# A change to a kernel

A Trainium2 kernel in Tile for eight cores. Each change is traced through the code before it is run; then its result is given, and at the end why.

## The inputs

From the reference program:

~~~python
kernel_name = 'mk_adaln_d1_jaxref_r4_cf851a'
_drawn_inputs = setup_float32
def setup_float32(seed: int=0):
    np.random.seed(seed)
    _w = jnp.asarray
    def _L0_attn_setup():
        import jax, jax.numpy as jnp
        import numpy as np
        B, SQ, H = (2, 512, 512)
        NH = 16
        HN = H // NH
        key = jax.random.key(0)
        ks = jax.random.split(key, 6)
        query = jax.random.normal(ks[0], (B, SQ, H), dtype=jnp.float32)
        k_in = jax.random.normal(ks[1], (B, SQ, H), dtype=jnp.float32)
        v_in = jax.random.normal(ks[2], (B, SQ, H), dtype=jnp.float32)
        Wqkv = jax.random.normal(ks[3], (3 * H, H), dtype=jnp.float32) * (1.0 / np.sqrt(H))
        Wproj = jax.random.normal(ks[4], (H, H), dtype=jnp.float32) * (1.0 / np.sqrt(H))
        bproj = jnp.zeros((H,), dtype=jnp.float32)
        return {'query': query, 'key': k_in, 'value': v_in, 'Wqkv': Wqkv, 'Wproj': Wproj, 'bproj': bproj}
    _L0_attn_in = _L0_attn_setup()
    def _L0_ffn_setup():
        import jax, jax.numpy as jnp
        import numpy as np
        B, S, D, H = (4, 512, 512, 2048)
        def fwht(x):
            orig_shape = x.shape
            n = orig_shape[-1]
            x = x.reshape(-1, n)
            h = 1
            while h < n:
                xb = x.reshape(-1, n // (2 * h), 2, h)
                a = xb[:, :, 0, :]
                b = xb[:, :, 1, :]
                x = jnp.stack([a + b, a - b], axis=2).reshape(-1, n)
                h *= 2
            scale = jnp.asarray(1.0 / np.sqrt(n), dtype=x.dtype)
            return (x * scale).reshape(orig_shape)
        key = jax.random.key(0)
        kx, k1, k2, k3 = jax.random.split(key, 4)
        x = jax.random.normal(kx, (B, S, D), dtype=jnp.float32)
        W1 = jax.random.normal(k1, (H, D), dtype=jnp.float32) * (1.0 / np.sqrt(D))
        W2 = jax.random.normal(k2, (D, H), dtype=jnp.float32) * (1.0 / np.sqrt(H))
        W3 = jax.random.normal(k3, (H, D), dtype=jnp.float32) * (1.0 / np.sqrt(D))
        return {'x': x, 'W1': W1, 'W2': W2, 'W3': W3}
    _L0_ffn_in = _L0_ffn_setup()
    _L0_c = _w((lambda *s: np.random.randn(*s).astype(np.float32) * 0.05)(2, 512))
    _L0_wmod = _w((lambda *s: np.random.randn(*s).astype(np.float32) * 0.05)(512, 6 * 512) * 512 ** (-0.5))
    _d = {'L0_attn_query': _L0_attn_in['query'], 'L0_attn_key': _L0_attn_in['key'], 'L0_attn_value': _L0_attn_in['value'], 'L0_attn_Wqkv': _L0_attn_in['Wqkv'], 'L0_attn_Wproj': _L0_attn_in['Wproj'], 'L0_attn_bproj': _L0_attn_in['bproj'], 'L0_ffn_W1': _L0_ffn_in['W1'], 'L0_ffn_W2': _L0_ffn_in['W2'], 'L0_ffn_W3': _L0_ffn_in['W3'], 'L0_c': _L0_c, 'L0_wmod': _L0_wmod}
    _x0 = _d['L0_attn_query']
    _d['L0_attn_query'] = jax.random.normal(jax.random.fold_in(jax.random.key(0), 1), (2, 2048, 512), dtype=_x0.dtype)
    del _x0
    return _d
def setup_float32(seed=0):
    import zlib
    import numpy as np
    out = dict(_drawn_inputs(seed))
    spreads = {'L0_attn_bproj': (0.0, 1.191)}
    factors = {'L0_attn_Wqkv': 3.951, 'L0_attn_Wproj': 3.93}
    for name, (base, spread) in spreads.items():
        noise = np.random.default_rng([zlib.crc32(name.encode()), seed]).standard_normal(out[name].shape)
        drawn = base * np.exp(spread * noise) if base else spread * noise
        out[name] = jnp.asarray(drawn.astype(out[name].dtype))
    for name, factor in factors.items():
        out[name] = (out[name] * factor).astype(out[name].dtype)
    return out
def setup_inputs():
    return {k: jnp.asarray(v).astype(jnp.bfloat16) for k, v in setup_float32(0).items()}
~~~

## The kernel

This version passes the check below.

~~~python
import contextlib
import numpy as np
import ml_dtypes
import concourse.bass as bass
import concourse.tile as tile
from concourse import mybir
BF = mybir.dt.bfloat16
F32 = mybir.dt.float32
AF = mybir.ActivationFunctionType
ALU = mybir.AluOpType
ET = mybir.EngineType
GROUPS = [list(range(8))]
NORM = 1.0 / float(np.sqrt(32.0))
SHIFT = 62.0
EPS = 1e-5
PIECES = [(0, 64), (512, 64), (1024, 64), (1536, 64)]
PIECE_OF = [0, 0, 1, 1, 2, 2, 3, 3]
LAST_QC = (1, 3, 5, 7)
def input_shard_spec():
    eight = ("core_a", "core_b", "hbm")
    return {
        "L0_ffn_W1": (eight, None),
        "L0_ffn_W3": (eight, None),
        "L0_ffn_W2": (eight, None),
        "L0_attn_Wproj": (eight, None),
    }
def _hadamard(n):
    h = np.ones((1, 1), np.float32)
    while h.shape[0] < n:
        h = np.block([[h, h], [h, -h]])
    return h
def kernel(tc, ins, outs):
    nc = tc.nc
    out = outs[0]
    x = ins["L0_attn_query"]
    xf = x[:, :, :].rearrange("b t d -> (b t) d")
    wqkv = ins["L0_attn_Wqkv"]
    wmod = ins["L0_wmod"]
    cin = ins["L0_c"]
    ident_d = nc.inline_tensor(np.eye(128, dtype=np.float32).astype(ml_dtypes.bfloat16), "ident_const")
    had_d = nc.inline_tensor(_hadamard(128).astype(ml_dtypes.bfloat16), "had_const")
    pid = nc.partition_id()
    b_own = pid // 4
    half = (pid // 2) % 2
    par = pid % 2
    with contextlib.ExitStack() as st:
        const = st.enter_context(tc.sbuf_pool(name="const", bufs=1))
        work = st.enter_context(tc.sbuf_pool(name="work", bufs=2))
        ppool = st.enter_context(tc.sbuf_pool(name="ppool", bufs=2))
        psum = st.enter_context(tc.psum_pool(name="psum", bufs=1))
        pv = {}
        spare = {}
        spool = [None, None]
        rot = [["MA", "MB"], 0]
        held = [None]
        def open_phase(name, banks):
            if spool[0] is not None:
                spool[1].close()
            spool[1] = contextlib.ExitStack()
            spool[0] = spool[1].enter_context(tc.psum_pool(name=name, bufs=1))
            rot[0] = banks
            rot[1] = 0
        slow = {}
        last = [None]
        now = [0]
        pending = {}
        def mtile(shape, dtype, name):
            banks = rot[0]
            order = [banks[(rot[1] + i) % len(banks)] for i in range(len(banks))]
            order = [t for t in order if t != held[0]]
            tag = next((t for t in order if slow.get(t, 0) <= now[0]), order[0])
            rot[1] = banks.index(tag) + 1
            last[0] = tag
            slow.pop(tag, None)
            if tag in pending:
                pending.pop(tag)()
            return (psum if tag == "MA" else spool[0]).tile(shape, dtype, name=name, tag=tag)
        def hold():
            held[0] = last[0]
        def release():
            held[0] = None
        st.callback(lambda: spool[1].close())
        score = contextlib.ExitStack()
        st.callback(score.close)
        spsum = score.enter_context(tc.psum_pool(name="psS", bufs=1))
        Sq = [spsum.tile([128, 2, 512], F32, name=f"Sq{i}", tag=f"S{i}") for i in range(2)]
        open_phase("psA", ["MA", "MC"])
        xb = [const.tile([128, 8, 512], BF, name=f"xb{i}", tag="og", bufs=2) for i in range(2)]
        wm = [const.tile([128, 4, 512], BF, name=f"wm{i}", tag="fw", bufs=2) for i in range(2)]
        wmr = const.tile([128, 4, 256], BF, name="wmr")
        call = const.tile([12, 128], BF, name="call")
        ident = const.tile([128, 128], BF, name="ident")
        had = const.tile([128, 128], BF, name="had")
        bp = const.tile([1, 512], BF, name="bp")
        xr = const.tile([128, 4, 512], BF, name="xr")
        def load_x(eng, n0, n):
            eng.dma_start(
                out=xb[n0 // 8][:, n0 % 8 : n0 % 8 + n, :],
                in_=xf[bass.ds(b_own * 2048 + 128 * n0, 128 * n), :].rearrange("(n p) d -> p n d", p=128),
            )
        load_x(nc.sync, 0, 2)
        load_x(nc.scalar, 2, 2)
        nc.gpsimd.dma_start(out=call[0:4, :], in_=cin[bass.ds(b_own, 1), :].rearrange("b (k p) -> (b k) p", p=128))
        nc.gpsimd.dma_start(out=call[4:12, :], in_=cin[:, :].rearrange("b (k p) -> (b k) p", p=128))
        nc.gpsimd.dma_start(out=ident[:], in_=ident_d[:, :])
        for i in range(2):
            nc.scalar.dma_start(
                out=wm[i][:], in_=wmod[:, 512 * i : 512 * i + 512].rearrange("(k p) n -> p k n", p=128)
            )
        WT = const.tile([128, 4, 4, 96], BF, name="WT")
        base = (half * 8 + par) * 96
        for i in range(4):
            nc.sync.dma_start_transpose(out=WT[:, :, i, :], in_=wqkv[bass.ds(base + 192 * i, 96), :])
        load_x(nc.sync, 4, 4)
        load_x(nc.sync, 8, 4)
        load_x(nc.sync, 12, 4)
        mhalf = const.tile([128, 4], F32, name="mhalf")
        nc.vector.memset(mhalf[:], -0.5)
        Vaug = const.tile([128, 16, 4, 33], BF, name="Vaug")
        nc.vector.memset(Vaug[:, :, :, 32:33], 1.0)
        ones = const.tile([1, 128], BF, name="ones")
        nc.vector.memset(ones[:], 1.0)
        warm = const.tile([128, 512], BF, name="warm")
        nc.vector.memset(warm[:], 0.0)
        hT = const.tile([128, 4, 2048], BF, name="hT")
        mv = const.tile([128, 16, 2], F32, name="mv")
        KT = const.tile([128, 2048], BF, name="KT")
        QT = const.tile([128, 2048], BF, name="QT")
        WR = const.tile([128, 4, 3, 128], BF, name="WR")
        sT = const.tile([128, 12], BF, name="sT")
        msc = const.tile([128, 8], F32, name="msc")
        def pe_warm(n):
            wt = psum.tile([128, 512], F32, name="wt", tag="PV")
            for _ in range(n):
                nc.tensor.matmul(wt[:], warm[:, 0:128], warm[:], start=True, stop=True)
        xns = {}
        def ln_chunk(j):
            xc = xb[j // 2][:, 4 * (j % 2) : 4 * (j % 2) + 4, :]
            xn = work.tile([128, 4, 512], BF, name="xn")
            stt = work.tile([128, 4, 6], F32, name="stt")
            ve = work.tile([128, 4], F32, name="ve")
            rs = work.tile([128, 4], F32, name="rs")
            for t in range(4):
                nc.vector.bn_stats(stt[:, t, :], xc[:, t, :])
                nc.vector.bn_aggr(mv[:, 4 * j + t, :], stt[:, t, :])
                yield
            nc.vector.tensor_scalar(ve[:], mv[:, 4 * j : 4 * j + 4, 1], EPS, None, op0=ALU.add)
            nc.gpsimd.tensor_tensor(rs[:], ve[:], mhalf[:], ALU.pow)
            yield
            for t in range(4):
                n = 4 * j + t
                nc.vector.tensor_scalar(
                    xn[:, t, :], xc[:, t, :], mv[:, n, 0:1], rs[:, t : t + 1], op0=ALU.subtract, op1=ALU.mult
                )
                if t % 2:
                    yield
            xns[j] = xn
        def h_chunk(j, engs):
            xn = xns.pop(j)
            for c2 in range(2):
                T = mtile([128, 2, 512], BF, "T")
                for c in range(2):
                    ch = 2 * c2 + c
                    for t in range(4):
                        nc.tensor.transpose(
                            T[:, c, 128 * t : 128 * t + 128], xn[:, t, 128 * ch : 128 * ch + 128], ident[:]
                        )
                    if c == 0:
                        hold()
                        yield ("c", 512)
                release()
                for c in range(2):
                    ch = 2 * c2 + c
                    o = hT[:, ch, 512 * j : 512 * j + 512]
                    if engs[ch] == "a":
                        nc.scalar.activation(
                            out=o, in_=T[:, c, :], func=AF.Identity, scale=msc[:, 4 + ch : 5 + ch], bias=msc[:, ch : ch + 1]
                        )
                    else:
                        nc.vector.tensor_scalar(
                            o, T[:, c, :], msc[:, 4 + ch : 5 + ch], msc[:, ch : ch + 1], op0=ALU.mult, op1=ALU.add
                        )
                yield ("c", 512)
        def mod_own():
            th = const.tile([12, 128], F32, name="th")
            nc.scalar.activation(out=th[:], in_=call[:], func=AF.Tanh, scale=0.5)
            sl = const.tile([12, 128], F32, name="sl")
            slb = const.tile([12, 128], BF, name="slb")
            nc.vector.scalar_tensor_tensor(sl[:], th[:], 1.0, call[:], op0=ALU.add, op1=ALU.mult)
            nc.vector.tensor_scalar(slb[:], sl[:], 0.5, None, op0=ALU.mult)
            yield
            ps_c = mtile([128, 12], BF, "ps_c")
            nc.tensor.transpose(ps_c[:], slb[:], ident[0:12, 0:12])
            nc.vector.tensor_copy(sT[:], ps_c[:])
            yield
            ps_m = mtile([128, 8], F32, "ps_m")
            for m in range(8):
                for k in range(4):
                    nc.tensor.matmul(
                        ps_m[:, m : m + 1],
                        wm[m // 4][:, k, 128 * (m % 4) : 128 * (m % 4) + 128],
                        sT[:, k : k + 1],
                        start=(k == 0),
                        stop=(k == 3),
                    )
            nc.vector.tensor_copy(msc[:, 0:4], ps_m[:, 0:4])
            nc.vector.tensor_scalar(msc[:, 4:8], ps_m[:, 4:8], 1.0, None, op0=ALU.add)
        def reorder_w():
            for t, eng in ((1, nc.scalar), (0, nc.gpsimd), (2, nc.scalar)):
                o = WR[:, :, t, :].rearrange("p c (i d) -> p c i d", i=4)
                i = WT[:, :, :, 32 * t : 32 * t + 32]
                if eng is nc.scalar:
                    eng.copy(o, i)
                else:
                    eng.tensor_copy(o, i)
        W13s = const.tile([128, 2, 4, 256], BF, name="W13s")
        W2s = const.tile([128, 16, 64], BF, name="W2s")
        Wps = const.tile([128, 4, 64], BF, name="Wps")
        W13 = const.tile([128, 8, 2, 4, 256], BF, name="W13")
        W2g = const.tile([128, 8, 16, 64], BF, name="W2g")
        PM = const.tile([128, 8, 512], BF, name="PM")
        pms = const.tile([128, 512], BF, name="pms")
        ga = const.tile([128, 512], F32, name="ga")
        gb = const.tile([128, 512], F32, name="gb")
        cb1 = const.tile([128, 512], F32, name="cb1")
        sb = const.tile([128, 512], F32, name="sb")
        def broadcast(dst, src, pattern="R p f -> S p R f", stream=None):
            with tc.collective(replica_groups=GROUPS, shared_outs=[dst], sems=1, stream=stream) as cc:
                inc = cc.remote_dma_broadcast_einops(dst, src, remote_sem=cc.sems[0], repeat=pattern)
                cc.wait_inc(cc.sems[0], inc, acquire=[dst])
        def weights_load():
            nc.sync.dma_start_transpose(out=W2s[:], in_=ins["L0_ffn_W2"][:, :])
            nc.sync.dma_start_transpose(out=Wps[:], in_=ins["L0_attn_Wproj"][:, :])
            nc.sync.dma_start_transpose(out=W13s[:, 0], in_=ins["L0_ffn_W1"][:, :])
            nc.sync.dma_start_transpose(out=W13s[:, 1], in_=ins["L0_ffn_W3"][:, :])
            nc.sync.dma_start(out=had[:], in_=had_d[:, :])
            nc.sync.dma_start(
                out=wmr[:], in_=wmod[:, bass.ds(pid * 256 + 1024, 256)].rearrange("(k p) n -> p k n", p=128)
            )
            nc.sync.dma_start(out=bp[:], in_=ins["L0_attn_bproj"][:].unsqueeze(0))
            for p, (q0, T) in enumerate(PIECES):
                for b in range(2):
                    nc.sync.dma_start(out=xr[64 * b : 64 * b + T, p, :], in_=x[b, bass.ds(pid * T + q0, T), :])
        W2h = const.tile([128, 16, 64], BF, name="W2h")
        had16 = [None]
        def weights_gp():
            srep = const.tile([128, 4, 2, 64], BF, name="srep")
            seen = const.tile([128, 2], BF, name="seen")
            cur = W2s
            for s in range(4):
                h = 1 << s
                nxt = const.tile([128, 16, 64], BF if s == 3 else F32, name=f"fw{s}", tag="fw", bufs=2)
                cv = cur[:].rearrange("p (a two h) d -> p a two h d", two=2, h=h)
                nv = nxt[:].rearrange("p (a two h) d -> p a two h d", two=2, h=h)
                nc.gpsimd.tensor_tensor(nv[:, :, 0], cv[:, :, 0], cv[:, :, 1], ALU.add)
                yield
                nc.gpsimd.tensor_tensor(nv[:, :, 1], cv[:, :, 0], cv[:, :, 1], ALU.subtract)
                yield
                cur = nxt
                if s == 0:
                    nc.gpsimd.tensor_copy(pms[:, 0:256], Wps[:].rearrange("p a b -> p (a b)"))
                    for w in range(2):
                        nc.gpsimd.tensor_copy(seen[:, w : w + 1], W13s[:, w, 3, 255:256])
                    next(w13)
            had16[0] = (srep, cur)
            for k in range(4):
                nc.gpsimd.tensor_copy(srep[:, k, 0, :], sT[:, 4 + k : 5 + k].to_broadcast([128, 64]))
                nc.gpsimd.tensor_copy(srep[:, k, 1, :], sT[:, 8 + k : 9 + k].to_broadcast([128, 64]))
            yield
        def weights_w13():
            dst = W13[:].rearrange("p r a b c -> p r (a b c)")
            with tc.collective(replica_groups=GROUPS, shared_outs=[dst], sems=1) as cc:
                inc = cc.remote_dma_broadcast_einops(
                    dst, W13s[:].rearrange("p a b c -> p (a b c)"), remote_sem=cc.sems[0], repeat="R p f -> S p R f"
                )
                yield
                cc.wait_inc(cc.sems[0], inc, acquire=[dst])
        def weights_pe():
            srep, cur = had16[0]
            ps_r = mtile([128, 256], F32, "ps_r")
            for k in range(4):
                nc.tensor.matmul(ps_r[:], srep[:, k, :, :], wmr[:, k, :], start=(k == 0), stop=(k == 3))
            nc.vector.tensor_copy(pms[:, 256:512], ps_r[:])
            yield ("c", 1024)
            for hh in range(2):
                ps_h = mtile([128, 8, 64], F32, "ps_h")
                nc.tensor.matmul(ps_h[:], had[:], cur[:, 8 * hh : 8 * hh + 8, :], start=True, stop=True)
                nc.vector.tensor_copy(W2h[:, 8 * hh : 8 * hh + 8, :], ps_h[:])
                yield ("c", 512)
            broadcast(PM[:], pms[:])
            broadcast(W2g[:].rearrange("p r a b -> p r (a b)"), W2h[:].rearrange("p a b -> p (a b)"))
        def weights_post():
            mods = PM[:, :, 256:512].rearrange("p (m h) f -> p m h f", h=2)
            def guard(dst, m):
                sg = work.tile([128, 512], F32, name="sg", tag="tA")
                d = dst[:].rearrange("p (h f) -> p h f", h=2)
                s_ = sg[:].rearrange("p (h f) -> p h f", h=2)
                nc.vector.tensor_scalar(s_, mods[:, m], 0.0, 0.5, op0=ALU.is_ge, op1=ALU.subtract)
                nc.vector.scalar_tensor_tensor(d, mods[:, m], -1.0, mods[:, m], op0=ALU.mult, op1=ALU.max)
                nc.vector.scalar_tensor_tensor(d, d, 0.25, s_, op0=ALU.max, op1=ALU.mult)
            guard(ga, 0)
            guard(gb, 3)
            nc.gpsimd.tensor_copy(sb[:].rearrange("p (h f) -> p h f", h=2), mods[:, 1])
            nc.gpsimd.tensor_scalar(
                cb1[:].rearrange("p (h f) -> p h f", h=2), mods[:, 2], 1.0, None, op0=ALU.add
            )
        def proj_t(t, j, dst):
            for ch in range(4):
                nc.tensor.matmul(
                    dst, WR[:, ch, t, :], hT[:, ch, 512 * j : 512 * j + 512], start=(ch == 0), stop=(ch == 3)
                )
        def proj_steps(t, j, dst):
            hold()
            for ch in range(4):
                nc.tensor.matmul(
                    dst, WR[:, ch, t, :], hT[:, ch, 512 * j : 512 * j + 512], start=(ch == 0), stop=(ch == 3)
                )
                if ch < 3:
                    yield ("c", 512)
            release()
        def k_chunk(j, dst, eng=None):
            proj_t(1, j, dst)
            if eng == "a":
                nc.scalar.copy(KT[:, 512 * j : 512 * j + 512], dst)
            else:
                nc.vector.tensor_copy(KT[:, 512 * j : 512 * j + 512], dst)
        def q_chunk(j, dst, eng=None):
            proj_t(0, j, dst)
            nc.vector.tensor_copy(QT[:, 512 * j : 512 * j + 512], dst)
        def v_chunk(j, dst, eng=None):
            for t in range(4):
                n = 4 * j + t
                for ch in range(4):
                    nc.tensor.matmul(
                        dst[:, 128 * t : 128 * t + 128],
                        hT[:, ch, 128 * n : 128 * n + 128],
                        WR[:, ch, 2, :],
                        start=(ch == 0),
                        stop=(ch == 3),
                    )
            o = Vaug[:, 4 * j : 4 * j + 4, :, 0:32]
            i = dst.rearrange("p (t h d) -> p t h d", t=4, h=4)
            if eng == "a":
                nc.scalar.copy(o, i)
            else:
                nc.vector.tensor_copy(o, i)
        hid = const.tile([128, 16, 128], BF, name="hid")
        units = [
            (qc, ktp, h) for j in range(4) for qc in range(2) for ktp in (2 * j, 2 * j + 1) for h in range(4)
        ]
        units += [(qc, ktp, h) for qc in range(2, 8) for ktp in range(8) for h in range(4)]
        NA = 32
        NG = len(units) // 2
        groups = [units[2 * i : 2 * i + 2] for i in range(NG)]
        rstat = const.tile([128, 2, 8], F32, name="rstat")
        nc.vector.memset(rstat[:], 1.0)
        send = [const.tile([128, 8, 64], BF, name=f"send{J}") for J in range(4)]
        recv = [const.tile([128, 8, 64], BF, name=f"recv{J}") for J in range(4)]
        P_tiles = {}
        fillers = []
        urgent = []
        events = []
        S_tiles = {}
        def emit_qk(gs, nbuf):
            for g in gs:
                i = (g - (NA if nbuf == 3 else 0)) % nbuf
                S_tiles[g] = (spsum if i < 2 else spool[0]).tile([128, 2, 512], F32, name="S", tag=f"S{i}")
            for kk in range(2):
                for g in gs:
                    for u, (qc, ktp, h) in enumerate(groups[g]):
                        kt = 2 * ktp + kk
                        nc.tensor.matmul(
                            S_tiles[g][:, u, 256 * kk : 256 * kk + 256],
                            KT[32 * h : 32 * h + 32, 128 * kt : 128 * kt + 128],
                            QT[32 * h : 32 * h + 32, 256 * qc : 256 * qc + 256],
                            start=True,
                            stop=True,
                        )
        def emit_exp(g):
            P = ppool.tile([128, 2, 512], BF, name="P", bufs=5)
            nc.scalar.activation(out=P[:], in_=S_tiles.pop(g)[:], func=AF.Exp, scale=NORM, bias=-SHIFT)
            P_tiles[g] = P
        def emit_pv(g):
            P = P_tiles.pop(g)
            for u, (qc, ktp, h) in enumerate(groups[g]):
                if ktp == 0 and h == 0:
                    pool, tag = (spool[0], "MB") if qc == 1 else (psum, "PV")
                    bank = pool.tile([128, 512], F32, name="PV", tag=tag)
                    pv[qc] = bank[:, 0:264].rearrange("p (a b d) -> p a b d", a=2, b=4)
                    spare[qc] = bank[:, 264:512]
                for kk in range(2):
                    for qb in range(2):
                        kt = 2 * ktp + kk
                        nc.tensor.matmul(
                            pv[qc][:, qb, h, :],
                            P[:, u, 256 * kk + 128 * qb : 256 * kk + 128 * qb + 128],
                            Vaug[:, kt, h, :],
                            start=(kt == 0 and h == 0 and qb == 0),
                            stop=(kt == 15 and h == 3 and qb == 1),
                            skip_group_check=True,
                        )
                if ktp == 7 and h == 3:
                    finish_pv(qc)
                    events.append((now[0] + (2 if qc < 2 else 3), finish_qc, qc))
                    if qc in LAST_QC:
                        events.append((now[0] + 6, start_ffn, PIECE_OF[qc]))
                    if qc in (2, 4):
                        urgent.append(q_filler(qc // 2 + 1))
        def start_ffn(p):
            urgent.append(ffn_a(p))
            fillers.append(ffn_b(p, now[0]))
        norm_ctx = {}
        bad = const.tile([128, 16], BF, name="bad")
        bads = const.tile([128, 8, 16], BF, name="bads")
        flag = const.tile([1, 1], mybir.dt.int32, name="flag")
        def guard_send():
            nc.vector.tensor_scalar(bad[:, 0:8], rstat[:, 0, :], 1e30, None, op0=ALU.is_gt)
            nc.vector.tensor_scalar(bad[:, 8:16], rstat[:, 1, :], 1e-30, None, op0=ALU.is_lt)
            broadcast(bads[:], bad[:], stream="bad")
        def guard_flag():
            pb = mtile([1, 128], F32, "pb")
            nc.tensor.matmul(
                pb[:], Vaug[:, 0, 0, 32:33], bads[:].rearrange("p r f -> p (r f)"), start=True, stop=True
            )
            fm = work.tile([1, 1], F32, name="fm", bufs=1)
            nc.vector.tensor_reduce(fm[:], pb[:], axis=mybir.AxisListType.X, op=ALU.max)
            nc.vector.tensor_scalar(flag[:], fm[:], 1.0, None, op0=ALU.min)
        def exact_attention(qt):
            ctx = work.tile([128, 4, 32], BF, name="ctxs", tag="ctx")
            for h in range(4):
                r = slice(32 * h, 32 * h + 32)
                S = spool[0].tile([128, 2048], F32, name="SS", tag="SS")
                for c in range(4):
                    nc.tensor.matmul(
                        S[:, 512 * c : 512 * c + 512],
                        QT[r, 128 * qt : 128 * qt + 128],
                        KT[r, 512 * c : 512 * c + 512],
                        start=True,
                        stop=True,
                    )
                mx = work.tile([128, 1], F32, name="mx", bufs=1)
                nc.vector.tensor_reduce(mx[:], S[:], axis=mybir.AxisListType.X, op=ALU.max)
                nb = work.tile([128, 1], F32, name="nb", bufs=1)
                nc.vector.tensor_scalar(nb[:], mx[:], -NORM, None, op0=ALU.mult)
                P = const.tile([128, 2048], BF, name="Ps", tag="og", bufs=2)
                nc.scalar.activation(out=P[:], in_=S[:], func=AF.Exp, scale=NORM, bias=nb[:])
                PT = const.tile([128, 16, 128], BF, name="PTs", tag="og", bufs=2)
                for k2 in range(2):
                    tp = spool[0].tile([128, 8, 128], BF, name="tps", tag="TT")
                    for k in range(8):
                        kt = 8 * k2 + k
                        nc.tensor.transpose(tp[:, k, :], P[:, 128 * kt : 128 * kt + 128], ident[:])
                    nc.vector.tensor_copy(PT[:, 8 * k2 : 8 * k2 + 8, :], tp[:])
                p = psum.tile([128, 33], F32, name="pvs", tag="PV")
                for kt in range(16):
                    nc.tensor.matmul(p[:], PT[:, kt, :], Vaug[:, kt, h, :], start=(kt == 0), stop=(kt == 15))
                rl = work.tile([128, 1], F32, name="rls", bufs=1)
                nc.vector.reciprocal(rl[:], p[:, 32:33])
                nc.vector.tensor_scalar(ctx[:, h, :], p[:, 0:32], rl[:], None, op0=ALU.mult)
            pt = mtile([128, 128], BF, "pts")
            nc.tensor.transpose(pt[:], ctx[:].rearrange("p h d -> p (h d)"), ident[:])
            s0 = 2 * (qt % 4)
            nc.vector.tensor_copy(send[qt // 4][:, s0 : s0 + 2, :].rearrange("p s t -> p (s t)"), pt[:])
        def finish_pv(qc):
            p = pv.pop(qc)
            spare.pop(qc)
            rl = work.tile([128, 8], F32, name="rl")
            nc.vector.reciprocal(rl[:], p[:, :, :, 32].rearrange("p a b -> p (a b)"))
            ctx = work.tile([128, 2, 4, 32], BF, name="ctx")
            nc.vector.tensor_tensor(
                ctx[:].rearrange("p a b d -> p (a b) d"),
                p[:, :, :, 0:32].rearrange("p a b d -> p (a b) d"),
                rl[:].unsqueeze(2).to_broadcast([128, 8, 32]),
                ALU.mult,
            )
            nc.vector.tensor_tensor(rstat[:, 0, :], rstat[:, 0, :], rl[:], ALU.max)
            nc.vector.tensor_tensor(rstat[:, 1, :], rstat[:, 1, :], rl[:], ALU.min)
            norm_ctx[qc] = ctx
        def send_qc(qc):
            ctx = norm_ctx.pop(qc)
            pt = mtile([128, 256], BF, "pt")
            for qb in range(2):
                nc.tensor.transpose(
                    pt[:, 128 * qb : 128 * qb + 128], ctx[:, qb].rearrange("p h d -> p (h d)"), ident[:]
                )
            p = PIECE_OF[qc]
            nc.vector.tensor_copy(
                send[p][:, 4 * (qc % 2) : 4 * (qc % 2) + 4, :].rearrange("p s t -> p (s t)"), pt[:]
            )
            if qc in LAST_QC:
                exchange(p)
            yield ("c", 256)
        def finish_qc(qc):
            urgent.insert(0, send_qc(qc))
        def exchange(p):
            with tc.collective(replica_groups=GROUPS, shared_outs=[recv[p][:]], sems=1) as cc:
                inc = cc.remote_dma_broadcast_einops(
                    recv[p][:], send[p][:], remote_sem=cc.sems[0], rearrange="R p S f -> S p R f"
                )
                cc.wait_inc(cc.sems[0], inc, acquire=[recv[p][:]])
        def dummy(cols):
            if spare:
                w_, start = next(iter(spare.values())), False
            else:
                w_, start = mtile([128, 512], F32, "wd")[:], True
            while cols > 0:
                n = w_.shape[-1]
                nc.tensor.matmul(w_, warm[:, 0:128], warm[:, 0:n], start=start, stop=True, skip_group_check=True)
                cols -= n
        x2s, h2s, ready_at = {}, {}, {}
        sides = []
        posts = []
        direct = [False]
        defer = [False]
        def ffn_a(J):
            t0 = work.tile([128, 512], F32, name="t0", tag="tA")
            x2 = work.tile([128, 512], F32, name="x2", bufs=3)
            nh = 2 if direct[0] else 1
            W, R = 512 // nh, 8 // nh
            for hf in range(nh):
                sl = slice(W * hf, W * hf + W)
                m0 = mtile([128, W], F32, "m0")
                hold()
                for ch in range(4):
                    nc.tensor.matmul(
                        m0[:],
                        recv[J][:, 2 * ch : 2 * ch + 2, :],
                        PM[:, R * hf : R * hf + R, 64 * ch : 64 * ch + 64],
                        start=(ch == 0),
                        stop=False,
                    )
                    yield ("c", W)
                release()
                nc.tensor.matmul(m0[:], ones[:], bp[:, sl], start=False, stop=True)
                nc.vector.tensor_tensor(t0[:, sl], m0[:], ga[:, sl], ALU.mult)
                if hf < nh - 1:
                    yield ("c", W)
            ln = ln2(J, t0, x2)
            next(ln)
            sides.append(ln)
            yield ("stop", W)
        def ln2(J, t0, x2):
            nh = 2 if direct[0] else 1
            sls = [slice(512 // nh * i, 512 // nh * (i + 1)) for i in range(nh)]
            s6 = work.tile([128, 2, 6], F32, name="s6")
            m2 = work.tile([128, 2], F32, name="m2")
            for sl in sls:
                nc.vector.scalar_tensor_tensor(x2[:, sl], t0[:, sl], 2.0, xr[:, J, sl], op0=ALU.mult, op1=ALU.add)
            for i, sl in enumerate(sls):
                nc.vector.bn_stats(s6[:, i, :], x2[:, sl])
            nc.vector.bn_aggr(m2[:], s6[:, 0:nh, :])
            v2 = work.tile([128, 1], F32, name="v2")
            r2 = work.tile([128, 1], F32, name="r2")
            nc.vector.tensor_scalar(v2[:], m2[:, 1:2], EPS, None, op0=ALU.add)
            nc.gpsimd.tensor_tensor(r2[:], v2[:], mhalf[:, 0:1], ALU.pow)
            t1 = work.tile([128, 512], F32, name="t1", tag="tA")
            h2 = work.tile([128, 512], BF, name="h2", bufs=3)
            for sl in sls:
                nc.vector.scalar_tensor_tensor(
                    t1[:, sl], x2[:, sl], m2[:, 0:1], cb1[:, sl], op0=ALU.subtract, op1=ALU.mult
                )
            if nh == 1:
                yield
            for sl in sls:
                nc.vector.scalar_tensor_tensor(h2[:, sl], t1[:, sl], r2[:], sb[:, sl], op0=ALU.mult, op1=ALU.add)
            x2s[J], h2s[J] = x2, h2
            ready_at[J] = now[0]
            yield
        def ffn_b(J, slot):
            yield ("until", slot)
            while not direct[0] and (J not in h2s or now[0] <= ready_at[J] + 2):
                yield ("wait", 1)
            x2, h2 = x2s.pop(J), h2s.pop(J)
            if not direct[0]:
                dummy(1024)
                yield ("c", 1024)
            h2T = work.tile([128, 4, 128], BF, name="h2T")
            nh = 2 if direct[0] else 1
            for hf in range(nh):
                n = 4 // nh
                mt = mtile([128, n, 128], BF, "mt")
                for c in range(n):
                    ch = n * hf + c
                    nc.tensor.transpose(mt[:, c, :], h2[:, 128 * ch : 128 * ch + 128], ident[:])
                if nh == 2 and hf == 0:
                    nc.scalar.copy(h2T[:, 0:n, :], mt[:])
                else:
                    nc.vector.tensor_copy(h2T[:, n * hf : n * hf + n, :], mt[:])
            yield ("c", 512)
            yield ("wait", 1)
            gu = None
            for i in range(8):
                m = mtile([128, 2, 2, 128], F32, "mgu")
                hold()
                for w in range(2):
                    for q in range(2):
                        for ch in range(4):
                            nc.tensor.matmul(
                                m[:, w, q, :],
                                W13[:, i, w, ch, 128 * q : 128 * q + 128],
                                h2T[:, ch, :],
                                start=(ch == 0),
                                stop=(ch == 3),
                            )
                        if w + q < 2:
                            yield ("c", 512)
                release()
                if direct[0] and gu is None:
                    n, gate, up = 2, m[:, 0], m[:, 1]
                else:
                    if gu is None:
                        gu = work.tile([128, 2, 4, 128], F32, name="gu", bufs=2)
                    lo = 2 * (i % 2)
                    nc.vector.tensor_copy(gu[:, :, lo : lo + 2, :], m[:])
                    if i % 2 == 0 and i < 7:
                        yield ("c", 512)
                        continue
                    n, gate, up = 4, gu[:, 0], gu[:, 1]
                    gu = None
                def post(n=n, gate=gate, up=up, o=2 * i + 2 - n):
                    tt = work.tile([128, 4, 128], F32, name="tt", bufs=1)
                    uu = work.tile([128, 4, 128], F32, name="uu", bufs=1)
                    nc.scalar.activation(out=tt[:, 0:n], in_=gate, func=AF.Tanh, scale=0.5)
                    yield
                    nc.vector.scalar_tensor_tensor(uu[:, 0:n], tt[:, 0:n], 1.0, gate, op0=ALU.add, op1=ALU.mult)
                    nc.vector.tensor_tensor(hid[:, o : o + n, :], uu[:, 0:n], up, ALU.mult)
                if direct[0] and not defer[0]:
                    for _ in post():
                        pass
                else:
                    posts.append(post())
                yield ("c", 512)
            t2 = work.tile([128, 512], F32, name="t2", tag="tA")
            ob = work.tile([128, 512], BF, name="ob")
            nh = 2 if J == 3 else 1
            nq = 2
            W = 512 // nh // nq
            R = 8 // nh // nq
            def down(mo, q, os):
                for o in os:
                    nc.tensor.matmul(
                        mo[:], hid[:, o, :], W2g[:, R * q : R * q + R, o, :], start=(o == 0), stop=(o == 15)
                    )
                    if o < 15:
                        yield ("c", W)
            def output(mo, q):
                sl = slice(W * q, W * q + W)
                nc.vector.tensor_tensor(t2[:, sl], mo[:], gb[:, sl], ALU.mult)
                nc.vector.scalar_tensor_tensor(
                    ob[:, sl], t2[:, sl], 1.0 / float(np.sqrt(2048.0)), x2[:, sl], op0=ALU.mult, op1=ALU.add
                )
            yield ("down", 0)
            for hf in range(nh):
                qs = range(hf * nq, hf * nq + nq)
                if direct[0]:
                    mos = {q: mtile([128, W], F32, "mo") for q in qs}
                    for os in (range(14), range(14, 16)):
                        for q in qs:
                            yield from down(mos[q], q, os)
                            if os[-1] == 15:
                                yield ("last" if q == 2 * nh - 1 else "c", W)
                                output(mos[q], q)
                else:
                    for q in qs:
                        mo = mtile([128, W], F32, "mo")
                        hold()
                        yield from down(mo, q, range(16))
                        if q == 2 * nh - 1:
                            yield ("last", 0)
                        output(mo, q)
                        release()
                        if q < 2 * nh - 1:
                            yield ("stop", W)
                sl = slice(W * nq * hf, W * nq * (hf + 1))
                g_ = const.tile([128, 8, W * nq], BF, name="og", tag="og", bufs=2)
                broadcast(g_[:], ob[:, sl], stream=f"out{hf}")
                q0 = PIECES[J][0]
                for b in range(2):
                    (nc.sync if b == 0 or J < 3 else nc.scalar).dma_start(
                        out=out[b, q0 : q0 + 512, sl].rearrange("(R t) d -> t R d", R=8),
                        in_=g_[64 * b : 64 * b + 64, :, :],
                    )
                yield ("stop", W)
        def chunk(j):
            yield from h_chunk(j, "vvvv")
            yield ("wait", 1)
            dst = mtile([128, 512], F32, "mk")
            k_chunk(j, dst[:])
            yield ("c", 2048)
            dst = mtile([128, 512], F32, "mv")
            v_chunk(j, dst[:])
            yield ("c", 2048)
        def q_filler(j):
            dst = mtile([128, 512], F32, "mq")
            yield from proj_steps(0, j, dst[:])
            nc.vector.tensor_copy(QT[:, 512 * j : 512 * j + 512], dst[:])
            yield ("stop", 512)
        with tc.manual_schedule(engines={ET.PE, ET.Activation, ET.DVE, ET.Pool}):
            credit = [0]
            blocked = [0]
            holder = [fillers]
            def drain(gen):
                for _ in gen:
                    pass
            def advance(gens):
                for sd in list(gens):
                    if next(sd, 1) is not None:
                        gens.remove(sd)
            def fill(slot, budget, floor=0, mid=None):
                got = -credit[0]
                if mid is None:
                    advance(sides)
                while got < budget:
                    if mid is not None and got >= budget // 2:
                        mid()
                        mid = None
                        advance(sides)
                    queue = holder[0] if held[0] is not None else (urgent or fillers)
                    holder[0] = queue
                    if not queue or (queue is fillers and slot < blocked[0]):
                        break
                    try:
                        kind, v = next(queue[0])
                    except StopIteration:
                        queue.pop(0)
                        continue
                    if kind == "wait":
                        blocked[0] = slot + v
                    elif kind == "until":
                        blocked[0] = v
                    elif kind == "stop":
                        got += v
                        break
                    else:
                        got += v
                if mid is not None:
                    if got + 128 <= floor // 2 and (spare or held[0] is None):
                        dummy(floor // 2 - got)
                        got = floor // 2
                    mid()
                    advance(sides)
                credit[0] = min(0, budget - got)
                if got + 128 <= floor and (spare or held[0] is None):
                    dummy(floor - got)
            def run_events():
                for e in sorted([e for e in events if e[0] <= now[0]], key=lambda e: e[0]):
                    events.remove(e)
                    e[1](e[2])
            def weave(gen, other):
                for v in gen:
                    for o in other:
                        next(o, None)
                    yield v
                drain(other[0])
            mo_ = mod_own()
            l0 = ln_chunk(0)
            for _ in range(3):
                next(l0)
            next(mo_)
            next(l0)
            next(l0)
            pe_warm(30)
            next(mo_)
            drain(l0)
            drain(mo_)
            reorder_w()
            l1 = ln_chunk(1)
            for i, _ in enumerate(h_chunk(0, "avav")):
                if i % 2:
                    pe_warm(3 * i - 1)
                    next(l1, None)
                    next(l1, None)
            k_chunk(0, mtile([128, 512], F32, "mk")[:], "a")
            q_chunk(0, Sq[0][:, 0, :])
            v_chunk(0, Sq[1][:, 0, :], "a")
            weights_load()
            drain(l1)
            w13 = weights_w13()
            wg = weights_gp()
            cur = None
            for g in range(NA):
                now[0] = g
                if g % 8 == 0:
                    j = g // 8 + 1
                    if j > 1:
                        drain(chunks[0])
                        if chunks[0] in fillers:
                            fillers.remove(chunks[0])
                    if j < 3:
                        chunks = [weave(chunk(j), [ln_chunk(j + 1), wg])]
                        fillers.append(chunks[0])
                    elif j == 3:
                        drain(wg)
                        drain(w13)
                        chunks = [chunk(j)]
                        fillers.append(chunks[0])
                    else:
                        fillers.append(weights_pe())
                        fillers.append(q_filler(1))
                emit_qk([g], 2)
                emit_exp(g)
                if g >= 2:
                    emit_pv(g - 2)
                run_events()
                if g >= 2:
                    fill(g, 1000)
            for f in fillers:
                drain(f)
            fillers.clear()
            for g in (NA, NA + 1):
                now[0] = g
                emit_qk([g], 3)
                emit_pv(g - 2)
            open_phase("psB", ["MA"])
            for g in range(NA, NG + 2, 2):
                now[0] = g
                if g == NA + 4:
                    weights_post()
                if g < NG:
                    if g > NA:
                        emit_qk([g, g + 1], 3)
                    emit_exp(g)
                    ready = list(posts)
                    advance(ready)
                    emit_exp(g + 1)
                    if g == NA + 2:
                        run_events()
                    if g == NA:
                        dummy(1536)
                    else:
                        fill(g, 2048, 1280, run_events)
                    for po in ready:
                        drain(po)
                        posts.remove(po)
                if g > NA:
                    emit_pv(g - 2)
                    emit_pv(g - 1)
            direct[0] = defer[0] = True
            spool[1].close()
            spool[0] = None
            score.close()
            open_phase("psC", ["MA", "X0", "X1", "X2", "X3", "X4", "X5"])
            assert [e[1] for e in sorted(events, key=lambda e: e[0])] == [finish_qc, start_ffn]
            work_left = (v for f in urgent + fillers for v in f)
            def run_left(cols, upto):
                got = 0
                while got < cols:
                    kind, v = next(work_left, ("end", 0))
                    now[0] += 3
                    got += v
                    if kind in (upto, "end"):
                        break
                return got
            for sd in sides:
                drain(sd)
            sides.clear()
            dummy(max(0, 1536 - run_left(1536, "down")))
            for _ in send_qc(7):
                pass
            guard_send()
            for po in posts:
                drain(po)
            posts.clear()
            defer[0] = False
            dummy(max(0, 6000 - run_left(6000, "last")))
            drain(ffn_a(3))
            sides.clear()
            dummy(max(0, 8000 - run_left(8000, "last")))
            fin = ffn_b(3, 0)
            for i, (kind, v) in enumerate(fin):
                now[0] += 3
                if kind == "wait":
                    dummy(1024)
                    run_left(1e9, "end")
                if i == 16:
                    guard_flag()
        spool[1].close()
        spool[0] = None
        unsafe = nc.values_load(flag[0:1, 0:1], min_val=0, max_val=1)
        with tc.If(unsafe == 1):
            open_phase("psD", ["MA", "X0"])
            slow.clear()
            for qt in range(16):
                exact_attention(qt)
                if qt % 4 == 3:
                    exchange(qt // 4)
            for J in range(4):
                for _ in ffn_a(J):
                    pass
                sides.clear()
                for _ in ffn_b(J, 0):
                    now[0] += 3
            spool[1].close()
            spool[1] = contextlib.ExitStack()
~~~

## The check

Each version is built for the chip and then run in the instruction-level simulator with its race detector on. The run must end, and the outputs must be finite and agree with the reference within bounds. A version can fail by a data race, a semaphore race, a deadlock, NaN or inf, wrong values, a read of memory that it has not written, or a refusal by the build. The simulator fills memory that was never written with NaN and refuses most reads of bytes that still belong to an earlier tile. Tile gives a tile its slot at its first write; tiles of one tag take their slots in the order in which the code first writes them, while other ready work may be reordered; a deadlock over slots is found when the kernel is built.

## Change 1, to the kernel above

~~~diff
--- before.py
+++ after.py
@@ -402,10 +402,8 @@
                 if ktp == 7 and h == 3:
                     finish_pv(qc)
                     events.append((now[0] + (2 if qc < 2 else 3), finish_qc, qc))
-                    if qc in LAST_QC:
-                        events.append((now[0] + 6, start_ffn, PIECE_OF[qc]))
-                    if qc in (2, 4):
-                        urgent.append(q_filler(qc // 2 + 1))
+                    if qc == 4:
+                        urgent.append(q_filler(3))
         def start_ffn(p):
             urgent.append(ffn_a(p))
             fillers.append(ffn_b(p, now[0]))
@@ -489,6 +487,7 @@
             )
             if qc in LAST_QC:
                 exchange(p)
+                events.append((now[0] + 4, start_ffn, p))
             yield ("c", 256)
         def finish_qc(qc):
             urgent.insert(0, send_qc(qc))
@@ -633,7 +632,7 @@
             t2 = work.tile([128, 512], F32, name="t2", tag="tA")
             ob = work.tile([128, 512], BF, name="ob")
             nh = 2 if J == 3 else 1
-            nq = 2
+            nq = 4 // nh
             W = 512 // nh // nq
             R = 8 // nh // nq
             def down(mo, q, os):
@@ -650,6 +649,8 @@
                     ob[:, sl], t2[:, sl], 1.0 / float(np.sqrt(2048.0)), x2[:, sl], op0=ALU.mult, op1=ALU.add
                 )
             yield ("down", 0)
+            while posts and not direct[0]:
+                yield ("wait", 1)
             for hf in range(nh):
                 qs = range(hf * nq, hf * nq + nq)
                 if direct[0]:
@@ -698,7 +699,7 @@
         with tc.manual_schedule(engines={ET.PE, ET.Activation, ET.DVE, ET.Pool}):
             credit = [0]
             blocked = [0]
-            holder = [fillers]
+            holder = [None]
             def drain(gen):
                 for _ in gen:
                     pass
@@ -715,14 +716,14 @@
                         mid()
                         mid = None
                         advance(sides)
-                    queue = holder[0] if held[0] is not None else (urgent or fillers)
-                    holder[0] = queue
-                    if not queue or (queue is fillers and slot < blocked[0]):
-                        break
+                    if held[0] is None:
+                        if not urgent and (not fillers or slot < blocked[0]):
+                            break
+                        holder[0] = (urgent or fillers)[0]
                     try:
-                        kind, v = next(queue[0])
+                        kind, v = next(holder[0])
                     except StopIteration:
-                        queue.pop(0)
+                        (urgent if holder[0] in urgent else fillers).remove(holder[0])
                         continue
                     if kind == "wait":
                         blocked[0] = slot + v
@@ -797,6 +798,7 @@
                     else:
                         fillers.append(weights_pe())
                         fillers.append(q_filler(1))
+                        fillers.append(q_filler(2))
                 emit_qk([g], 2)
                 emit_exp(g)
                 if g >= 2:
@@ -840,7 +842,7 @@
             spool[0] = None
             score.close()
             open_phase("psC", ["MA", "X0", "X1", "X2", "X3", "X4", "X5"])
-            assert [e[1] for e in sorted(events, key=lambda e: e[0])] == [finish_qc, start_ffn]
+            assert [e[1] for e in events] == [finish_qc]
             work_left = (v for f in urgent + fillers for v in f)
             def run_left(cols, upto):
                 got = 0
~~~

### Trace

1. Hunks in order.
 - emit_pv: drops the `start_ffn` event and `q_filler(2)`; keeps `q_filler(3)` at qc 4 (QT, events, urgent).
 - send_qc: appends `start_ffn` four ticks after the exchange (recv, PM readers).
 - ffn_b: `nq = 4 // nh`, so for J<3 W=128, R=2 and four `mo` tiles; J=3 keeps nq=2, W=128.
 - ffn_b: a wait on `posts` before the down projection (hid).
 - fill: `holder` now holds a generator, not a list.
 - phase A: `q_filler(2)` joins the fillers (banks MA/MC, QT columns 1024:1536).
 - the assert expects only `finish_qc`.

2. Is QT written in time? Queries qc 4 and 5 read QT 1024:1536 from g=64. The new filler is drained by `for f in fillers: drain(f)` before g=32. hT and WR are complete by then (chunk 3 is drained at g=24). q_filler(3) is queued at g=80, when emit_pv(79) closes qc 4, and qc 6 starts at g=96; step 4 places it.

3. Does the generator holder lose a hold? With `held` set, `next(holder[0])` resumes exactly the generator that holds the bank, even if `send_qc` was inserted at `urgent[0]`. A generator calls `release()` before its end, so StopIteration comes unheld, and `.remove` finds it in one of the two lists. The phase A drain resumes the held filler first. Closed.

4. Phase B by hand (MA the only filler bank, 2048 columns a slot).
 - send_qc(1) runs at g=38, start event 42. ffn_a(0) at 44 and 46; ready_at=46.
 - ffn_b(0): transposes at 50, i=0 at 52, send_qc(2) takes 256 at 54, i=7 ends at 66. At 68 it yields "down", finds the last post in `posts` and waits; the post is drained after that fill.
 - At 70 send_qc(3) runs, then q0. q1, q2, q3 run from 74 to 78; no stop separates them since the stop test is still `q < 2 * nh - 1`.
 - ffn_a(1) at 80 and 82, q_filler(3) at 84, before 96. ffn_b(1): i=0 at 88, i=7 at 102, wait at 104, q0 at 106. start_ffn(2) fires at 106.
 - ffn_a(2) at 108 and 110, then q1..q3 of piece 1 at 112 to 116. ffn_b(2): transposes at 118, i=0..3 at 120..126.

 The wait therefore makes every hid post precede the down matmuls that read it. The last filled slot leaves ffn_b(2) after i=3.

5. Is the new assert true? finish_qc(6) has time 115 and is served at 116. emit_pv(127) at g=128 appends (131, finish_qc, 7), and no fill follows. Events is that single entry. send_qc(7) later appends a start event that nothing consumes; ffn_a(3) and ffn_b(3) are called directly.

6. Tag tA (two slots): t2 of piece 1 is first written at 106 and read until 116, while t0 and t1 of piece 2 are written at 110. Is a third slot needed? t0 is last read by the x2 operation, which precedes t1's first write in ln2, so t1 can take t0's freed slot. Only two are live at once.

7. Could the new wait be skipped with posts pending, since it tests `not direct[0]`? At the switch ffn_b(2) is before i=4. `run_left(1536, "down")` runs three yields of i=4. Then send_qc(7), and the pending post of i=3 is drained. `defer[0] = False` precedes the rest, so i=4..7 post inline. hid is whole before down.

8. Banks in phase C, seven in rotation. Call i=7's bank k; run_left(6000) stops inside i=7 at 6144. `dummy(0)` takes k+1 without a write, and ffn_a(3) takes k+2 and k+3. The second run_left finishes i=7 and its post, then mos take k+4, k+5, k+6, k. It stops at 8064, after output of q0 and within q1. dummy(0) takes k+1, the two `mt` take k+2 and k+3, and dummy(1024) takes k+4, whose mo is already read. Then `run_left(1e9, "end")` finishes q1..q3. No live bank is reused. "last" still comes at q=1, not at the final q=3, but the generator is resumed to its end.

9. Down operands: `W2g[:, R * q : R * q + R, o, :]` is 2×64=128 columns, matching mo [128,128]; q=0..3 covers all eight ranks. gb, x2 and ob slices are 128 wide. `W * nq` is 512 for J<3 and 256 for J=3, so the broadcast and output shapes are unchanged. One tile has one accumulation group, and the Trainium skill's PSUM page ties the clear of written bits to the bank; separate tiles that are live at once have separate banks.

10. The `tc.If` branch is built too. psD has banks ["MA", "X0"], and direct is true, so for J<3 `mos = {q: mtile([128, W], F32, "mo") for q in qs}` makes four tiles on two banks: MA, X0, MA, X0. The code writes 14 matmuls of each q, then o=14,15 and output. Does mos[2] wait for mos[0], whose last reads are written later? In code order alone this would be a cycle. This branch stands outside `manual_schedule`, however. First writes on tag MA stay in order, mos[0] then mos[2]; the o=14,15 matmuls of mos[0] touch only slots already held, its output takes a free slot each for t2 and ob, and both are ready work, so they can be issued ahead of mos[2]. That frees MA, likewise X0 for mos[3]. ob is complete before the broadcast through its data dependence. The cycle opens provided the scheduler passes over the blocked matmul on the same engine; in order it would deadlock.

11. Other buffers: x2 and h2 have three buffers and never more than three live pieces; ctx has two, and each send follows its finish by a few slots. Exchanges keep one order on all cores.

12. Weighing: the manual schedule closes throughout, with the post wait guarding hid. The riskiest new access is mos[2]'s first write in psD; it is closed by that branch lying after the `with tc.manual_schedule(...)` block, where ready work may be reordered. A slot deadlock at build is the main remaining danger. The forecast is a pass.

Verdict before the run: it passes the check (chance of passing: 60 in 100).

### Result

The version passed the check.

## Why change 1 passed

A near version read memory that it had not written, or went out of bounds:

~~~text
concourse.bass_interp.WorkerFailure: Worker process crashed during simulation: 1 (exit code 1), 2 (exit code 1), 3 (exit code 1), 4 (exit code 1), 5 (exit code 1), 6 (exit code 1), 7 (exit code 1), 8 (exit code 1)
Worker 1 raised RuntimeError: Attempt to read data for sbuf tensor hid_173 (id: 40) accessed memory that's uninitialized
(The other workers' errors are in this exception's `raised`, and on stderr.)
~~~

From that version to this one:

~~~diff
--- before.py
+++ after.py
@@ -650,4 +650,6 @@
                 )
             yield ("down", 0)
+            while posts and not direct[0]:
+                yield ("wait", 1)
             for hf in range(nh):
                 qs = range(hf * nq, hf * nq + nq)
@@ -698,5 +700,5 @@
             credit = [0]
             blocked = [0]
-            holder = [fillers]
+            holder = [None]
             def drain(gen):
                 for _ in gen:
@@ -715,12 +717,12 @@
                         mid = None
                         advance(sides)
-                    queue = holder[0] if held[0] is not None else (urgent or fillers)
-                    holder[0] = queue
-                    if not queue or (queue is fillers and slot < blocked[0]):
-                        break
+                    if held[0] is None:
+                        if not urgent and (not fillers or slot < blocked[0]):
+                            break
+                        holder[0] = (urgent or fillers)[0]
                     try:
-                        kind, v = next(queue[0])
+                        kind, v = next(holder[0])
                     except StopIteration:
-                        queue.pop(0)
+                        (urgent if holder[0] in urgent else fillers).remove(holder[0])
                         continue
                     if kind == "wait":
~~~

The place likeliest to break is the handover of `hid` from gate/up to the down projection.

`post` writes `hid[:, o : o + n, :]` only after its `yield`. In phase B, `advance(ready)` emits the tanh, `fill` runs, and only then does `drain(po)` emit the multiply. For i=7 the post writes o=12..15.

With `nq = 4 // nh`, J=0 has W=128. At slot 68 an overshoot of 256 columns is carried in (`credit[0]` is -256), so 14 yields of 128 reach the 2048 budget. Without the wait, o=0..13 would be issued in that fill, and o=12 and 13 read columns not yet written. The near version lacks that wait; its message, uninitialized `hid_173`, fits this first read by piece 0.

In the earlier passing kernel W was 256: a 2048-column fill holds eight matmuls, so one begun in the slot after i=7 could not reach o=12 before the drain.

Here `while posts and not direct[0]: yield ("wait", 1)` ends the fill at 68, the post is drained after it, and down starts at 70. The rule, from the code and the message: a consumer must be emitted after its producer. Once `direct[0]` is true, posts are drained or run inline before down.

On a chip. No chip run of this version is shown, and a pass in the simulator leaves that open.

The trace in hindsight. Step 4 decides: it runs the slots and finds the post still pending at 68, so the wait holds down back until 70. It does not count what would happen without the wait: o=0..13 inside one fill.

Step 10 rests on a guess at the scheduler ("provided the scheduler passes over the blocked matmul"), and step 12 carries it on. The pass settles that the build accepts the four `mo` tiles on the two psD banks. Whether the simulator executed that branch is not shown. The recounted figures agree: 6144 and 8064 in step 8, and the times 115 and 131 in step 5.

To carry over. When a change narrows the matmuls of a woven generator, recount how many fit into one fill and whether the last operand's writer, emitted after that fill, still precedes its reader.
